# A change to a kernel

A Trainium2 kernel in raw Bass. Each change is traced through the code before it is run; then its result is given, and at the end why.

## The inputs

From the reference program:

~~~python
kernel_name = 'mk_conv_preact_d4_conv_nhwc768_r4_5d7ad4'
~~~

The reference program's inputs, by name, type and shape:

~~~text
x: float32 [8, 32, 32, 192]
L0_conv_w_qkv: float32 [192, 576]
L0_conv_b_qkv: float32 [576]
L0_conv_w_proj: float32 [192, 192]
L0_conv_b_proj: float32 [192]
L0_conv_rel_pos_h: float32 [63, 16]
L0_conv_rel_pos_w: float32 [63, 16]
L1_conv_registers: float32 [16, 192]
L1_conv_qkv_w: float32 [576, 192]
L1_conv_qkv_b: float32 [576]
L1_conv_out_w: float32 [192, 192]
L1_conv_out_b: float32 [192]
L2_conv_qkv_w: float32 [576, 192]
L2_conv_qkv_b: float32 [576]
L2_conv_proj_w: float32 [192, 192]
L2_conv_proj_b: float32 [192]
L2_conv_rel_pos_h: float32 [63, 16]
L2_conv_rel_pos_w: float32 [63, 16]
L3_conv_sin: float32 [32, 32, 16]
L3_conv_cos: float32 [32, 32, 16]
L3_conv_mask: float32 [12, 1024, 1024]
L3_conv_wq: float32 [192, 192]
L3_conv_bq: float32 [192]
L3_conv_wk: float32 [192, 192]
L3_conv_bk: float32 [192]
L3_conv_wv: float32 [192, 192]
L3_conv_bv: float32 [192]
L3_conv_lepe_w: float32 [5, 5, 1, 192]
L3_conv_lepe_b: float32 [192]
L3_conv_wo: float32 [192, 192]
L3_conv_bo: float32 [192]
~~~

## The kernel

This version passes the check below. Parts that the changes do not touch are left out, as marked.

~~~python
from contextlib import ExitStack
import numpy as np
import concourse.bass as bass
from concourse import mybir
ALU = mybir.AluOpType
ACT = mybir.ActivationFunctionType
AX = mybir.AxisListType
F32, BF16 = mybir.dt.float32, mybir.dt.bfloat16
P = 128
IMAGES, SIDE, CHANNELS, HEADS = 8, 32, 192, 12
TOKENS = SIDE * SIDE
DIM = CHANNELS // HEADS
GROUPS = 3
G = HEADS // GROUPS
HALF = CHANNELS // 2
CHUNKS = TOKENS // P
TILES = CHUNKS * G
Q = 32
BANK = 512
SCALE = float(DIM) ** -0.5
WINDOW, REGS = 7, 16
KEYS_W = 4 * P
# ... lines 23 to 26 left out
PAIRS = ((0, 0), (0, 1), (1, 0), (0, 2), (2, 0), (1, 1))
PARTS = 3
def alone(eng):
    eng.nop(nofuse=True)
def normalise_block(nc, sems, name, x_in, xn_out, stream_out, bias, gavg, lepe=None):
    with ExitStack() as ctx:
        def sb(n, shape):
            return ctx.enter_context(nc.sbuf_tensor(f"{name}_{n}", shape, F32))
        def sem(n):
            return sems.enter_context(nc.semaphore(f"{name}_{n}"))
        X = sb("x", [HALF, 2, TOKENS])
# ... lines 38 to 48 left out
        power = sb("power", [HALF, 2])
        rstd = sb("rstd", [HALF, 2])
        ps_g = ctx.enter_context(nc.psum_tensor(f"{name}_psg", [P, BANK], F32))
        loaded_c = sem("loaded_c")
        loaded_x = sem("loaded_x")
        stored_xn = sem("stored_xn")
        stored_st = sem("stored_st")
# ... lines 56 to 62 stand in the diff
        if lepe:
            VP = sb("vpad", [HALF, 2, PAD, PAD])
            CV = sb("conv", [HALF, 2, TOKENS])
            wv_sb = sb("wv", [HALF, 2, CHANNELS])
            bv_sb = sb("bv", [HALF, 2])
            lw_sb = sb("lw", [HALF, 2, TAPS * TAPS])
            lb_sb = sb("lb", [HALF, 2])
            wo_sb = sb("wo", [HALF, 2, CHANNELS])
            ps_v = ctx.enter_context(nc.psum_tensor(f"{name}_psv", [P, 4, BANK], F32))
# ... lines 72 to 78 left out
        DVE_STEPS = 11
# ... lines 80 to 82 left out
        def _(sp):
            sp.dma_start(bias_sb[:], bias).then_inc(loaded_c, 16)
            sp.dma_start(gavg_sb[:], gavg).then_inc(loaded_c, 16)
            if lepe:
                for dst, src in ((wv_sb, "wv"), (bv_sb, "bv"), (lw_sb, "lw"), (lb_sb, "lb"), (wo_sb, "wo")):
                    sp.dma_start(dst[:], lepe[src]).then_inc(loaded_c, 16)
# ... lines 89 to 96 left out
            sp.wait_ge(stored_xn, 16 * IMAGES)
            sp.wait_ge(stored_st, 16 * IMAGES)
        @block.vector
        def _(eng):
            if lepe:
                nc.vector.memset(VP[:], 0.0).then_inc(pad_set, 1)
            with eng.Fori(0, IMAGES) as b:
                base = b * DVE_STEPS
                eng.wait_ge(loaded_x, 16 * b + 16)
                for m in range(2):
                    for h in range(2):
                        nc.vector.bn_stats(stats[:, m, h, :], X[:, m, h * BANK:(h + 1) * BANK]).then_inc(dve, 1)
                eng.wait_ge(dve, base + 4)
# ... lines 110 to 112 left out
                eng.wait_ge(dve, base + 6)
                nc.vector.tensor_tensor(sq[:], mv[:, :, 0], mv[:, :, 0], ALU.mult).then_inc(dve, 1)
                nc.vector.tensor_copy(me[:, :, 0], mv[:, :, 0]).then_inc(dve, 1)
                eng.wait_ge(dve, base + 8)
                nc.vector.tensor_tensor(me[:, :, 1], sq[:], mv[:, :, 1], ALU.add).then_inc(dve, 1)
                eng.wait_ge(averaged, b + 1)
                nc.vector.tensor_copy(gm[:], ps_g[0:HALF, 0:4].rearrange("p (a b) -> p a b", a=2)).then_inc(dve, 1)
                eng.wait_ge(dve, base + 10)
                nc.vector.tensor_tensor(gsq[:], gm[:, :, 0], gm[:, :, 0], ALU.mult).then_inc(dve, 1)
# ... lines 122 to 128 stand in the diff
                if lepe:
                    eng.wait_ge(v_padded, 2 * b + 2)
                    for k in range(TAPS * TAPS):
                        dy, dx = divmod(k, TAPS)
                        for m in range(2):
                            n = NT * b + 2 * k + m
                            src = VP[:, m, dy:dy + SIDE, dx:dx + SIDE]
                            dst = CV[:, m, :].rearrange("p (a b) -> p a b", a=SIDE)
                            if k == 0:
                                ins = nc.vector.tensor_scalar(dst, src, lw_sb[:, m, 0:1], lb_sb[:, m:m + 1],
# ... lines 139 to 146 left out
                    for m in range(2):
                        nc.vector.tensor_tensor(ST[:, m, :], ps_v[0:HALF, 2 * m:2 * m + 2, :].rearrange("p a b -> p (a b)"),
                                                ST[:, m, :], ALU.add).then_inc(st_added, 1)
# ... lines 150 to 152 left out
        def _(pe):
            pe.wait_ge(loaded_c, 16 * consts)
            with pe.Fori(0, IMAGES) as b:
# ... lines 156 to 158 left out
                if lepe:
                    pe.wait_ge(xn_ready, 2 * b + 2)
                    for m in range(2):
                        for t in range(2):
                            for k in range(2):
                                last = nc.tensor.matmul(ps_v[0:HALF, 2 * m + t, :], wv_sb[:, k, m * HALF:(m + 1) * HALF],
                                                        XN[:, k, t * BANK:(t + 1) * BANK], start=k == 0, stop=k == 1)
                    last.then_inc(v_ready, 1)
                    pe.wait_ge(taps, NT * b + NT)
                    pe.wait_ge(v_padded, 2 * b + 2)
                    for m in range(2):
                        for t in range(2):
                            for k in range(2):
                                last = nc.tensor.matmul(ps_v[0:HALF, 2 * m + t, :], wo_sb[:, k, m * HALF:(m + 1) * HALF],
                                                        CV[:, k, t * BANK:(t + 1) * BANK], start=k == 0, stop=k == 1)
                    last.then_inc(o_ready, 1)
# ... lines 175 to 177 left out
        def _(act):
# ... lines 179 to 181 left out
            with act.Fori(0, IMAGES) as b:
# ... lines 183 to 185 left out
                if lepe:
                    act.wait_ge(v_ready, b + 1)
                    for m in range(2):
                        nc.scalar.activation(VP[:, m, 2:2 + SIDE, 2:2 + SIDE],
                                             ps_v[0:HALF, 2 * m:2 * m + 2, :].rearrange("p a (y x) -> p (a y) x", x=SIDE),
                                             ACT.Identity, bias=bv_sb[:, m:m + 1]).then_inc(v_padded, 1)
                act.wait_ge(stored_st, 16 * b + 16)
# ... lines 193 to 200 stand in the diff
def need(eng, sem, value, solo=False):
    if isinstance(value, int) and value <= 0:
        return
    eng.wait_ge(sem, value)
    if solo:
        alone(eng)
def attend_block(nc, sems, name, kind, xn, stream, w, ident):
    rel, window, rotary = kind == "rel", kind == "window", kind == "rotary"
    KTOK = TOKENS + (P if window else 0)
    VC = KTOK // P
    KEYS = KEYS_W if window else TOKENS
    SLOTS = 4 if window else 2
    PROBS = 2 if rotary else 4
    PTSLOTS = 1 if rotary else 2
    UNITS = GROUPS * IMAGES
    YS = 1 if rotary else 2
    LAG = 0 if rotary else 1
    WIDTHS = [BANK, BANK] + ([P] if window else [])
    PIECES = len(WIDTHS)
    STARTS = [BANK * i for i in range(PIECES)]
    with ExitStack() as ctx:
        def sb(n, shape, dt=F32):
            return ctx.enter_context(nc.sbuf_tensor(f"{name}_{n}", shape, dt))
        def sem(n):
            return sems.enter_context(nc.semaphore(f"{name}_{n}"))
        S = ctx.enter_context(nc.psum_tensor(f"{name}_S", [P, SLOTS, KEYS], F32))
        PT = ctx.enter_context(nc.psum_tensor(f"{name}_PT", [P, 2, BANK], F32))
        O = ctx.enter_context(nc.psum_tensor(f"{name}_O", [P, BANK], F32))
        M = ctx.enter_context(nc.psum_tensor(f"{name}_M", [P, BANK], F32))
        ident_sb = sb("ident", [P, P])
        wo_sb = sb("wo", [P, CHANNELS])
        wv_sb = sb("wv", [HALF, 2, G * DIM])
        bv_sb = sb("bv", [G * DIM, 1])
        XTOK = BANK if rotary else KTOK
        X = sb("X", [HALF, 2, XTOK])
        PTS = sb("PTS", [P, PTSLOTS, G, KEYS])
        OSB = sb("OSB", [P, BANK])
        Y = sb("Y", [HALF, YS, BANK])
        VT = sb("VT", [G * DIM, BANK])
        V = sb("V", [P, 2, VC, G, DIM])
        PROB = sb("PROB", [P, PROBS, KEYS])
        nmax = sb("nmax", [P, 4])
# ... lines 243 to 268 stand in the diff
            mask_sb = sb("mask", [P, G, CHUNKS, TOKENS])
            cos_sb = sb("cos", [P, BANK])
            sin_sb = sb("sin", [P, BANK])
            sign_sb = sb("sign", [P, 1])
        weights |= {"wv": wv_sb, "bv": bv_sb}
        NW = len(weights)
# ... lines 275 to 283 stand in the diff
            const |= {"sign": (sign_sb[:], w["sign"])}
# ... lines 285 to 299 stand in the diff
        tail_dve, tail_act = sem("tail_dve"), sem("tail_act")
        s_ready = sem("s_ready")
        max_done = sem("max_done")
        exp_done = sem("exp_done")
# ... lines 304 to 307 left out
        wo_loaded = sem("wo_loaded")
        y_stored = [sem(f"y_stored{s}") for s in range(YS)]
        inverted = sem("inverted")
        MASKS = 16 * CHUNKS // 2
        mask_loaded = [sem(f"mask_loaded{h}") for h in range(2)] if rotary else None
# ... lines 313 to 316 left out
        jobs = []
        def job(step, pe, dve=(), act=()):
            jobs.append((step, pe, list(dve), list(act)))
        def project(w_sb, rows, half):
            def run(n, par):
                cols = slice(STARTS[half], STARTS[half] + WIDTHS[half])
                if rotary:
                    cols = slice(0, BANK)
                    if half == 1:
                        nc.tensor.wait_ge(loaded_more, 16 * 3 * (n + 1))
                        alone(nc.tensor)
                for k in range(2):
                    last = nc.tensor.matmul(M[0:rows, 0:cols.stop - cols.start], w_sb[:, k, :], X[:, k, cols],
                                            start=k == 0, stop=k == 1)
                return last
            return run
# ... lines 333 to 335 left out
        def turn_v(half):
            blocks = 4 if half < 2 else 1
            def run(n, par):
                for j in range(blocks):
                    last = nc.tensor.transpose(M[:, 64 * j:64 * j + 64], VT[:, P * j:P * j + P],
                                               ident_sb[0:G * DIM, 0:G * DIM])
                return last
            def place(par):
                return nc.scalar.copy(V[:, par, 4 * half:4 * half + blocks, :, :],
                                      M[:, 0:64 * blocks].rearrange("p (j h d) -> p j h d", h=G, d=DIM))
            return run, place
        def add_v_jobs(step, halves):
            for i, half in enumerate(halves):
# ... lines 349 to 388 stand in the diff
                width = WIDTHS[piece]
                whole_made.append(len(jobs))
                job(step, project(weights["wqk"], P, piece), dve=[
                    ("free", piece),
                    lambda par, width=width: nc.vector.tensor_scalar(
                        whole[:, 0:width], M[:, 0:width], weights["bqk"][:, 0:1], None, ALU.add)])
                add_v_jobs(step + 1, [piece]) if piece < 2 else add_v_jobs(15, [piece])
        if rotary:
            whole_made = []
# ... lines 398 to 413 left out
        NJ = len(jobs)
        count_dve = [sum(callable(f) for f in j[2]) for j in jobs]
        count_act = [len(j[3]) for j in jobs]
        PD, PA = sum(count_dve), sum(count_act)
# ... lines 418 to 431 left out
        def _(sp):
            for dst, src in const.values():
                sp.dma_start(dst, src).then_inc(consts_loaded, 16)
            def load_x(b, half, done):
                if not rotary:
                    sp.dma_start(X[:, :, 0:TOKENS], xn[b]).then_inc(done, 16)
                    return
                cols = slice(half * BANK, (half + 1) * BANK)
                sp.dma_start(X[:], xn[b][:, :, cols]).then_inc(done, 16)
                sp.dma_start(cos_sb[:], w["cos"][:, cols]).then_inc(done, 16)
                sp.dma_start(sin_sb[:], w["sin"][:, cols]).then_inc(done, 16)
            for hg in range(GROUPS):
                def load(hg, b, par, first=False):
                    n = hg * IMAGES + b
# ... lines 446 to 489 stand in the diff
                load(hg, 1, 1)
                with sp.Fori(1, IMAGES // 2) as p:
                    load(hg, 2 * p, 0)
# ... lines 493 to 507 stand in the diff
                    pool.wait_ge(split, base + 2)
                    alone(pool)
                    nc.gpsimd.tensor_copy(mid, rest).then_inc(split, 1)
# ... lines 511 to 540 stand in the diff
            body(1, 1, False, False)
            with eng.Fori(1, UNITS // 2 - 1) as p:
                body(2 * p, 0, False, False)
                body(2 * p + 1, 1, False, False)
            body(UNITS - 2, 0, False, False)
# ... lines 546 to 548 left out
        def _(pe):
            def scores(u, par, tiles):
                todo = []
                need(pe, read_done, TILES * u + tiles[-1] - SLOTS + 1)
                for t in tiles:
# ... lines 554 to 561 stand in the diff
                                     (S[:, s, 3 * P:], QQ[:, g, cols], KK[:, par, g, TOKENS:])])
                    else:
                        todo.append([(S[:, s, h * BANK:(h + 1) * BANK], QQ[:, g, cols],
                                      KK[:, par, g, h * BANK:(h + 1) * BANK]) for h in range(2)])
                    if not rel and t == TILES // 2:
# ... lines 567 to 574 stand in the diff
                pe.wait_ge(exp_done, T + 1)
                for h in range(TURNS):
                    bank = t % 2 if window else h
                    if window:
                        need(pe, evac_act if t % 2 else evac_dve, EVACS * u + t // 2)
                    else:
                        need(pe, evac_act if h else evac_dve, T)
                    alone(pe)
                    for j in range(4):
                        k = BANK * h + P * j
                        last = nc.tensor.transpose(PT[:, bank, P * j:P * j + P], PROB[:, t % PROBS, k:k + P], ident_sb[:])
                    last.then_inc(turned, 1)
            def output(u, par, c):
# ... lines 588 to 592 left out
                alone(pe)
                k0 = min(max(c - 1, 0), CHUNKS - 3)
                blocks = [(k0 + j, j) for j in range(3)] + [(CHUNKS, 3)] if window else [(j, j) for j in range(CHUNKS)]
                for i, (vj, j) in enumerate(blocks):
                    for g in range(G):
                        last = nc.tensor.matmul(O[Q * g:Q * g + DIM, P * (c % 4):P * (c % 4) + P], V[:, par, vj, g, :],
                                                PTS[:, c % PTSLOTS, g, P * j:P * j + P],
                                                start=i == 0, stop=i == len(blocks) - 1)
                last.then_inc(pv_done, 1)
# ... lines 602 to 608 stand in the diff
            def tail(n, half, which, before):
                before()
                if which == 0:
                    pe.wait_ge(tail_dve, 4 * n + 2 * half + 1)
                    alone(pe)
                    for cc in range(4):
                        last = nc.tensor.matmul(M[:, P * cc:P * cc + P],
                                                inverse_wide[:, G * cc:G * cc + G, :].rearrange("p g x -> p (g x)"),
                                                ident_sb[:], start=True, stop=True)
                else:
                    if which == 1:
                        pe.wait_ge(tail_dve, 4 * n + 2 * half + 2)
                        if half == 0:
                            pe.wait_ge(wo_loaded, 16 * n + 16)
                    m = which - 1
                    last = nc.tensor.matmul(M[0:HALF, :], wo_sb[:, m * HALF:(m + 1) * HALF],
                                            OSB[:], start=True, stop=True)
# ... lines 626 to 640 stand in the diff
                before = (lambda: prep_out(pe, 0, NJ - 1)) if first else (lambda: tail_out(pe, u - 1, 0, 2))
                for t in range(TILES):
                    if t + SLOTS < TILES:
                        scores(u, par, [t + SLOTS])
                    turn(u, t)
                    if t % 4 == LAG:
                        if t >= 4:
                            output(u, par, t // 4 - 1)
                        elif not first:
                            output(u - 1, 1 - par, CHUNKS - 1)
                    if t in TAIL_AFTER and not first:
                        half, which = TAIL_AFTER[t]
                        tail(u - 1, half, which, before)
                        before = lambda half=half, which=which: tail_out(pe, u - 1, half, which)
                    if t in job_at and not last:
                        j = job_at[t]
                        prep(u + 1, 1 - par, j, before)
                        before = lambda j=j: prep_out(pe, u + 1, j)
                    if t in TAIL_AT:
                        half, which = TAIL_AT[t]
                        tail(u, half, which, before)
                        before = lambda half=half, which=which: tail_out(pe, u, half, which)
            def epilogue():
                n = UNITS - 1
                output(n, 1, CHUNKS - 1)
                before = lambda: tail_out(pe, n, 0, 2)
                for half, which in TAIL_AFTER.values():
                    tail(n, half, which, before)
                    before = lambda half=half, which=which: tail_out(pe, n, half, which)
            pairs(pe, prologue, body, epilogue)
        @block.vector
        def _(eng):
            def scale_k(n):
# ... lines 674 to 676 left out
                last.then_inc(w_scaled, 1)
            def prep(n, par, j):
                if not jobs[j][2]:
                    return
                eng.wait_ge(prep_ready, NJ * n + j + 1)
                done = sum(count_dve[:j])
                for f in jobs[j][2]:
                    if f == "wait":
                        eng.wait_ge(prep_dve, PD * n + done)
# ... lines 686 to 688 left out
                    else:
                        f(par).then_inc(prep_dve, 1)
                        done += 1
            def invert(n, half):
                eng.wait_ge(exp_done, TILES * n + 16 * half + 16)
# ... lines 694 to 697 left out
            def tail(n, half, which):
# ... lines 699 to 702 left out
                nc.vector.tensor_tensor(OSB[:], M[:], OSB[:], ALU.mult).then_inc(tail_dve, 1)
            def row_max(u, t):
                c, g = divmod(t, G)
                T = TILES * u + t
                eng.wait_ge(s_ready, T + 1)
                if rel:
                    nc.vector.tensor_reduce(nmax[:, t % 4:t % 4 + 1], S[:, t % SLOTS, :], AX.X, ALU.max,
                                            negate=True).then_inc(max_done, 1)
                    return
                need(eng, turned, TURNS * (T - PROBS + 1))
                if window:
                    add = mask_sb[:, 0 if c == 0 else 2 if c == CHUNKS - 1 else 1, :]
                else:
                    add = mask_sb[:, g, c, :]
                    if g == 0 and c % (CHUNKS // 2) == 0:
                        eng.wait_ge(mask_loaded[c // (CHUNKS // 2)], MASKS * (u + 1))
                alone(eng)
                nc.vector.tensor_tensor_reduce(out=PROB[:, t % PROBS, :], in0=S[:, t % SLOTS, :], in1=add, scale=-1.0,
                                               scalar=BIG, op0=ALU.add, op1=ALU.min,
                                               accum_out=nmax[:, t % 4:t % 4 + 1]).then_inc(max_done, 1)
            def evacuate(u, t):
                if window and t % 2:
                    return
                c, g = divmod(t, G)
                eng.wait_ge(turned, TURNS * (TILES * u + t) + 1)
                if g == 0:
# ... lines 729 to 737 stand in the diff
            def body(u, par, first, last):
                for t in range(SLOTS):
                    if t < 2 or window:
                        row_max(u, t)
                for t in range(TILES):
                    if not rotary and t + SLOTS < TILES:
# ... lines 744 to 750 stand in the diff
                    if t - 1 in job_at and not last:
                        prep(u + 1, 1 - par, job_at[t - 1])
                    if t - 1 in TAIL_AT:
                        tail(u, *TAIL_AT[t - 1])
# ... lines 755 to 757 left out
                    if rotary and t + 2 < TILES:
# ... lines 759 to 765 left out
        def _(act):
            def prep(n, par, j):
                if not jobs[j][3]:
                    return
                act.wait_ge(prep_ready, NJ * n + j + 1)
                for f in jobs[j][3]:
                    f(par).then_inc(prep_act, 1)
            def tail(n, half, which):
# ... lines 774 to 778 left out
                nc.scalar.copy(Y[:, k % YS, :], M[0:HALF, :]).then_inc(tail_act, 1)
            def exponential(u, t):
                T = TILES * u + t
                act.wait_ge(max_done, T + 1)
                if rel:
                    need(act, turned, TURNS * (T - PROBS + 1))
                src = S[:, t % SLOTS, :] if rel else PROB[:, t % PROBS, :]
                nc.scalar.activation(PROB[:, t % PROBS, :], src, ACT.Exp, bias=nmax[:, t % 4:t % 4 + 1],
                                     scale=1.0 if rel else -1.0, accum_out=sums[:, t:t + 1]).then_inc(exp_done, 1)
            def evacuate(u, t):
# ... lines 789 to 791 left out
                act.wait_ge(turned, TURNS * (TILES * u + t + 1))
# ... lines 793 to 795 left out
                nc.scalar.copy(PTS[:, c % PTSLOTS, g, k0:k0 + BANK], PT[:, 1, :]).then_inc(evac_act, 1)
            def outputs(u, half):
                act.wait_ge(pv_done, CHUNKS * u + 4 * half + 4)
                nc.scalar.copy(OSB[:], O[:]).then_inc(o_out, 1)
# ... lines 800 to 849 left out
def _layouts(inp):
# ... lines 851 to 860 left out
    wo = {0: inp["L0_conv_w_proj"], 1: inp["L1_conv_out_w"].T, 2: inp["L2_conv_proj_w"].T, 3: inp["L3_conv_wo"].T}
    bo = {0: inp["L0_conv_b_proj"], 1: inp["L1_conv_out_b"], 2: inp["L2_conv_proj_b"], 3: inp["L3_conv_bo"]}
    for i in range(4):
# ... lines 864 to 868 left out
        def by(b):
            return b.reshape(GROUPS, G * DIM)
        p = f"L{i}_"
        a[p + "wv"], a[p + "bv"] = _by_group(wv), by(bv)[:, :, None]
        a[p + "wo"] = _spread_heads(wo[i].T.reshape(CHANNELS, GROUPS, G * DIM).transpose(1, 0, 2)).transpose(0, 2, 1)
        a[p + "bo"] = bo[i].reshape(2, HALF).T
        if i in (0, 2):
            a[p + "wqk"] = np.concatenate([_by_group(wq), _by_group(wk)], axis=-1)
# ... lines 877 to 895 stand in the diff
                    a[p + "w" + n] = np.concatenate([_by_group(turned(wq)), _by_group(turned(wk))], axis=-1)
                    a[p + "b" + n] = np.concatenate([by(turned(bq)), by(turned(bk))], axis=-1)[:, :, None]
        if i == 1:
            regs = np.zeros((CHANNELS, P), f)
            regs[:, 0:REGS] = inp["L1_conv_registers"].T
            a[p + "regs"] = _halves(regs)
            mask = np.full((P, 3, KEYS_W), -1e30, f)
            for n, c, k0 in ((0, 0, 0), (1, 1, 0), (2, CHUNKS - 1, CHUNKS - 3)):
                q, k = P * c + np.arange(P), P * k0 + np.arange(3 * P)
# ... lines 905 to 932 left out
~~~

## The check

Each version is built for the chip and then run in the instruction-level simulator with its race detector on. The run must end, and the outputs must be finite and agree with the reference within bounds. A version can fail by a data race, a semaphore race, a deadlock, NaN or inf, wrong values, a read of memory that it has not written, or a refusal by the build. The simulator fills memory that was never written with NaN and refuses most reads of bytes that still belong to an earlier tile. The race detector takes semaphore waits and drains, with what follows from them, as order. Queue order serves between TensorE's matmuls and transposes, except in the row-tile case below; on another engine it does not order a compute instruction's write after an earlier compute instruction's read, whatever the distance. It also counts as data races, when nothing orders them, two engines on one PSUM bank and 32-partition quadrant, reads included; two matmuls from different row tiles of one tiling mode into one bank and quadrant; and two Pool instructions in which different Q7 cores both read or both write the same 16 partitions, the cores being counted from each operand's start partition. A wait on an engine's compute instruction covers its earlier compute instructions. Most reads of SBUF or PSUM bytes last written under another tensor's name are refused, padding included.

## Change 1, to the kernel above

~~~diff
--- before.py
+++ after.py
@@ -56,7 +56,6 @@
         power_set = sem("power_set")
         dve = sem("dve")
         averaged = sem("averaged")
-        exponent_set = sem("exponent_set")
         powered = sem("powered")
         xn_ready = sem("xn_ready")
         st_ready = sem("st_ready")
@@ -122,7 +121,7 @@
                 eng.wait_ge(dve, base + 11)
                 nc.vector.scalar_tensor_tensor(out=var[:], in0=gm[:, :, 1], scalar=GN_EPS, in1=gsq[:],
                                                op0=ALU.add, op1=ALU.subtract).then_inc(power_set, 1)
-                eng.wait_ge(powered, b + 1)
+                eng.wait_ge(powered, b + 2)
                 for m in range(2):
                     nc.vector.tensor_scalar(XN[:, m, :], X[:, m, :], gm[:, m, 0:1], rstd[:, m:m + 1],
                                             ALU.subtract, ALU.mult).then_inc(xn_ready, 1)
@@ -193,8 +192,8 @@
                 alone(act)
         @block.gpsimd
         def _(pool):
-            nc.gpsimd.memset(power[:], -0.5).then_inc(exponent_set, 1)
-            pool.wait_ge(exponent_set, 1)
+            nc.gpsimd.memset(power[:], -0.5).then_inc(powered, 1)
+            pool.wait_ge(powered, 1)
             with pool.Fori(0, IMAGES) as b:
                 pool.wait_ge(power_set, b + 1)
                 nc.gpsimd.tensor_tensor(rstd[:], var[:], power[:], ALU.pow).then_inc(powered, 1)
@@ -243,26 +242,26 @@
         sums = sb("sums", [P, TILES])
         inverse = sb("inverse", [P, TILES // 2])
         inverse_wide = sb("inverse_wide", [P, TILES // 2, Q])
+        KK = sb("KK", [P if rel else DIM * len(PAIRS), 2, G, KTOK], BF16)
         if rel:
-            QQ = sb("QQ", [3 * Q, 2, G, TOKENS])
-            KK = sb("KK", [3 * Q, 2, G, 2, BANK])
-            QK = sb("QK", [P, TOKENS])
+            QQ = sb("QQ", [P, 2, 2, G, TOKENS], BF16)
+            QREL = sb("QREL", [P, 2, G, TOKENS], BF16)
+            KREL = sb("KREL", [P, TOKENS], BF16)
             QC = sb("QC", [DIM, G, TOKENS])
-            tab_h = sb("tab_h", [DIM, 2, SIDE, Q])
+            RHW = sb("RHW", [2 * Q, G, TOKENS])
+            RP = sb("RP", [2 * Q, PARTS, G, TOKENS], BF16)
+            tab_h = sb("tab_h", [DIM, 2 * SIDE - 1])
             tab_w = sb("tab_w", [DIM, 2 * SIDE - 1])
-            weights = {"wqk": sb("wqk", [HALF, 2, P]), "bqk": sb("bqk", [P, 1])}
-            scaled = [(weights["wqk"][:, :, 64:]), (weights["bqk"][64:, :])]
         else:
             QQ = sb("QQ", [DIM * len(PAIRS), G, TOKENS], BF16)
-            KK = sb("KK", [DIM * len(PAIRS), 2, G, KTOK], BF16)
-            whole = sb("whole", [P, BANK])
-            split_parts = sb("split_parts", [P, PARTS, BANK], BF16)
-            parts = nc.dram_tensor(f"{name}_parts", (2, PARTS, P, KTOK), BF16).ap()
-            weights = {}
-            for n in ["qk"] + (["qkr"] if rotary else []):
-                weights["w" + n] = sb("w" + n, [HALF, 2, P])
-                weights["b" + n] = sb("b" + n, [P, 1])
-            scaled = [(t[:, :, 64:] if n[0] == "w" else t[64:, :]) for n, t in weights.items()]
+        whole = sb("whole", [P, BANK])
+        split_parts = sb("split_parts", [P, PARTS, BANK], BF16)
+        parts = nc.dram_tensor(f"{name}_parts", (2, PARTS, P, KTOK), BF16).ap()
+        weights = {}
+        for n in ["qk"] + (["qkr"] if rotary else []):
+            weights["w" + n] = sb("w" + n, [HALF, 2, P])
+            weights["b" + n] = sb("b" + n, [P, 1])
+        scaled = [(t[:, :, 64:] if n[0] == "w" else t[64:, :]) for n, t in weights.items()]
         if window:
             mask_sb = sb("mask", [P, 3, KEYS_W])
         if rotary:
@@ -275,9 +274,7 @@
         const = {"ident": (ident_sb[:], ident)}
         if rel:
             const |= {"tab_h": (tab_h[:], w["tab_h"]), "tab_w": (tab_w[:], w["tab_w"])}
-            for g in range(G):
-                for par in range(2):
-                    const[f"onehot{g}{par}"] = (KK[:, par, g, :, :], w["onehot"])
+            const |= {"ones": (PROB[:, 0, :], w["ones"]), "ones_rel": (PROB[:, 1, :], w["ones_rel"])}
         if window:
             const |= {"mask": (mask_sb[:], w["mask"]), "regs": (X[:, :, TOKENS:], w["regs"])}
         if rotary:
@@ -285,15 +282,19 @@
         consts_loaded = sem("consts_loaded")
         loaded = sem("loaded")
         w_scaled = sem("w_scaled")
+        PREPARED = 1 + (1 + 2 * G if rel else 0)
         loaded_more = sem("loaded_more") if rotary else None
-        prepared = sem("prepared")
         moved = sem("moved") if rel else None
+        rel_moved = sem("rel_moved") if rel else None
+        REL_MOVES = 8
+        split = sem("split")
+        parts_stored = sem("parts_stored")
+        k_loaded = sem("k_loaded")
+        QK_LOADS = len(PAIRS) * (3 if rel else 1)
         if not rel:
-            split = sem("split")
-            parts_stored = sem("parts_stored")
-            k_loaded = sem("k_loaded")
             q_loaded = [sem(f"q_loaded{h}") for h in range(2)]
-        SPLIT_STEPS = 4
+        SPLIT_STEPS, REL_STEPS = 4, 3 * G if rel else 0
+        UNIT_STEPS = SPLIT_STEPS * PIECES + REL_STEPS
         prep_ready = sem("prep_ready")
         prep_dve, prep_act = sem("prep_dve"), sem("prep_act")
         tail_ready = sem("tail_ready")
@@ -349,40 +350,44 @@
                 job(step + 2 * i, project(wv_sb, G * DIM, half), act=[v_out(half)])
                 run, place = turn_v(half)
                 job(step + 2 * i + 1, run, act=[place])
+        def free_whole(n, piece):
+            before = UNIT_STEPS * n + SPLIT_STEPS * piece - (REL_STEPS if piece == 0 else 0)
+            need(nc.vector, split, before, solo=True)
+            if rel:
+                need(nc.vector, moved, 16 * G * (PIECES * n + piece), solo=True)
         if rel:
-            for half in range(2):
-                job(7 + half, project(weights["wqk"], P, half), dve=[
-                    lambda par, half=half: nc.vector.tensor_scalar(
-                        QK[:, half * BANK:(half + 1) * BANK], M[:], weights["bqk"][:, 0:1], None, ALU.add)])
-            add_v_jobs(9, range(2))
+            whole_made = []
+            for piece, step in enumerate((1, 4)):
+                whole_made.append(len(jobs))
+                job(step, project(weights["wqk"], P, piece), dve=[
+                    ("free", piece),
+                    lambda par: nc.vector.tensor_scalar(whole[:], M[:], weights["bqk"][:, 0:1], None, ALU.add)])
             def relative(r):
                 def run(n, par):
                     if r == 0:
-                        need(nc.tensor, moved, 16 * 3 * G * (n + 1))
+                        nc.tensor.wait_ge(moved, 16 * G * PIECES * (n + 1))
                     alone(nc.tensor)
                     for il in range(4):
                         i, out = 4 * r + il, M[:, il * P:il * P + P]
                         by_row, by_col = QC[:, :, SIDE * i:SIDE * i + SIDE], QC[:, :, i:TOKENS:SIDE]
-                        table = tab_w[:, SIDE - 1 - i:2 * SIDE - 1 - i]
-                        nc.tensor.matmul(out[0:Q, :], tab_h[:, 0, i, :], by_row, start=True, stop=True)
-                        nc.tensor.matmul(out[Q:2 * Q, :], table, by_col, start=True, stop=True)
-                        last = nc.tensor.matmul(out[2 * Q:3 * Q, :], tab_h[:, 1, i, :], by_row, start=True, stop=True)
+                        lines = slice(SIDE - 1 - i, 2 * SIDE - 1 - i)
+                        nc.tensor.matmul(out[0:Q, :], tab_h[:, lines], by_row, start=True, stop=True)
+                        last = nc.tensor.matmul(out[Q:2 * Q, :], tab_w[:, lines], by_col, start=True, stop=True)
                     return last
                 def put(copy, quadrant):
                     def run(par):
                         rows = slice(Q * quadrant, Q * quadrant + Q)
                         src = M[rows].rearrange("p (i h x) -> p i h x", h=G, x=SIDE)
                         order = "p h (x i) -> p i h x" if quadrant == 1 else "p h (i x) -> p i h x"
-                        dst = QQ[rows, par].rearrange(order, **({"i": SIDE} if quadrant == 1 else {"x": SIDE}))
-                        return copy(dst[:, 4 * r:4 * r + 4, :, :], src)
+                        to = RHW[rows].rearrange(order, **({"i": SIDE} if quadrant == 1 else {"x": SIDE}))
+                        return copy(to[:, 4 * r:4 * r + 4, :, :], src)
                     return run
-                job(13 + r, run, dve=[put(nc.vector.tensor_copy, 0), put(nc.vector.tensor_copy, 1)],
-                    act=[put(nc.scalar.copy, 2)])
+                job(7 + r, run, dve=[put(nc.vector.tensor_copy, 0)], act=[put(nc.scalar.copy, 1)])
             for r in range(8):
                 relative(r)
-        if not rel:
-            def free_whole(n, piece):
-                need(nc.vector, split, SPLIT_STEPS * (PIECES * n + piece), solo=True)
+            add_v_jobs(15, range(2))
+            for g in range(G):
+                jobs[-G + g][3].append(lambda par, g=g: nc.scalar.copy(RP[:, 0, g, :], RHW[:, g, :]))
         if window:
             whole_made = []
             for piece, step in enumerate((7, 11, 14)):
@@ -446,44 +451,54 @@
                     for nm, dst in weights.items():
                         sp.dma_start(dst[:], w[nm][hg]).then_inc(loaded, 16)
                     load_x(b, 0, loaded)
+                    for piece in range(PIECES):
+                        if rotary and piece == 1:
+                            sp.wait_ge(prep_ready, NJ * n + NJ // 2)
+                            alone(sp)
+                            load_x(b, 1, loaded_more)
+                        cols = slice(STARTS[piece], STARTS[piece] + WIDTHS[piece])
+                        if rel:
+                            sp.wait_ge(prep_dve, PD * n + sum(count_dve[:whole_made[piece] + 1]))
+                            alone(sp)
+                            for g in range(G):
+                                sp.dma_start(QC[:, g, cols], whole[DIM * g:DIM * g + DIM, :]).then_inc(moved, 16)
+                        sp.wait_ge(split, UNIT_STEPS * n + SPLIT_STEPS * (piece + 1))
+                        alone(sp)
+                        sp.dma_start(parts[par, :, :, cols].rearrange("s r t -> r s t"),
+                                     split_parts[:, :, 0:WIDTHS[piece]]).then_inc(parts_stored, 16)
+                    sp.wait_ge(parts_stored, 16 * PIECES * (n + 1))
+                    alone(sp)
+                    for i, (_, part) in enumerate(PAIRS):
+                        sp.dma_start(KK[DIM * i:DIM * i + DIM, par], parts[par, part, G * DIM:, :].rearrange(
+                            "(g c) t -> c g t", c=DIM)).then_inc(k_loaded, 16)
                     if rel:
-                        sp.wait_ge(prep_dve, PD * n + 2)
+                        for v in range(2):
+                            for i, (part, _) in enumerate(PAIRS):
+                                sp.dma_start(QQ[DIM * i:DIM * i + DIM, par, v], parts[par, part, 0:G * DIM, :].rearrange(
+                                    "(g c) t -> c g t", c=DIM)).then_inc(k_loaded, 16)
+                        sp.wait_ge(split, UNIT_STEPS * (n + 1))
                         alone(sp)
-                        for g in range(G):
-                            q_rows, k_rows = QK[DIM * g:DIM * g + DIM, :], QK[64 + DIM * g:64 + DIM * g + DIM, :]
-                            sp.dma_start(QC[:, g, :], q_rows).then_inc(moved, 16)
-                            sp.dma_start(KK[0:DIM, par, g, 0, :], k_rows[:, 0:BANK]).then_inc(moved, 16)
-                            sp.dma_start(KK[2 * Q:2 * Q + DIM, par, g, 1, :], k_rows[:, BANK:]).then_inc(moved, 16)
-                    else:
-                        for piece in range(PIECES):
-                            if rotary and piece == 1:
-                                sp.wait_ge(prep_ready, NJ * n + NJ // 2)
-                                alone(sp)
-                                load_x(b, 1, loaded_more)
-                            cols = slice(STARTS[piece], STARTS[piece] + WIDTHS[piece])
-                            sp.wait_ge(split, SPLIT_STEPS * (PIECES * n + piece + 1))
-                            alone(sp)
-                            sp.dma_start(parts[par, :, :, cols].rearrange("s r t -> r s t"),
-                                         split_parts[:, :, 0:WIDTHS[piece]]).then_inc(parts_stored, 16)
-                        sp.wait_ge(parts_stored, 16 * PIECES * (n + 1))
-                        alone(sp)
-                        for i, (_, part) in enumerate(PAIRS):
-                            sp.dma_start(KK[DIM * i:DIM * i + DIM, par], parts[par, part, G * DIM:, :].rearrange(
-                                "(g c) t -> c g t", c=DIM)).then_inc(k_loaded, 16)
-                        for half in range(2):
-                            cols = slice(half * BANK, (half + 1) * BANK)
-                            need(sp, s_ready, TILES * (n - 1) + TILES // 2 * (half + 1), solo=True)
-                            for i, (part, _) in enumerate(PAIRS):
-                                sp.dma_start(QQ[DIM * i:DIM * i + DIM, :, cols],
-                                             parts[par, part, 0:G * DIM, cols].rearrange("(g c) t -> c g t", c=DIM)
-                                             ).then_inc(q_loaded[half], 16)
-                            if rotary and first:
-                                for c in range(half * CHUNKS // 2, (half + 1) * CHUNKS // 2):
-                                    need(sp, max_done, TILES * (n - 1) + G * (c + 1))
-                                    sp.dma_start(mask_sb[:, :, c, :], w["mask"][hg, c]).then_inc(mask_loaded[half], 16)
-                            elif rotary:
-                                sp.wait_ge(mask_loaded[half], MASKS * n)
-                                sp.sem_inc(mask_loaded[half], MASKS)
+                        for v in range(2):
+                            for part in range(2):
+                                to = 96 + DIM * part
+                                sp.dma_start(QQ[to:to + DIM, par, v], RP[DIM * v:DIM * v + DIM, part]).then_inc(rel_moved, 16)
+                        for part in range(PARTS):
+                            sp.dma_start(QREL[Q * part:Q * part + Q, par], RP[Q:2 * Q, part]).then_inc(rel_moved, 16)
+                        sp.dma_start(QREL[96:P, par], RP[0:Q, 2]).then_inc(rel_moved, 16)
+                    for half in range(0 if rel else 2):
+                        cols = slice(half * BANK, (half + 1) * BANK)
+                        need(sp, s_ready, TILES * (n - 1) + TILES // 2 * (half + 1), solo=True)
+                        for i, (part, _) in enumerate(PAIRS):
+                            sp.dma_start(QQ[DIM * i:DIM * i + DIM, :, cols],
+                                         parts[par, part, 0:G * DIM, cols].rearrange("(g c) t -> c g t", c=DIM)
+                                         ).then_inc(q_loaded[half], 16)
+                        if rotary and first:
+                            for c in range(half * CHUNKS // 2, (half + 1) * CHUNKS // 2):
+                                need(sp, max_done, TILES * (n - 1) + G * (c + 1))
+                                sp.dma_start(mask_sb[:, :, c, :], w["mask"][hg, c]).then_inc(mask_loaded[half], 16)
+                        elif rotary:
+                            sp.wait_ge(mask_loaded[half], MASKS * n)
+                            sp.sem_inc(mask_loaded[half], MASKS)
                     sp.wait_ge(prep_ready, NJ * n + NJ)
                     alone(sp)
                 load(hg, 0, 0, first=True)
@@ -493,15 +508,18 @@
                     load(hg, 2 * p + 1, 1)
         @block.gpsimd
         def _(pool):
-            def split_unit(n):
+            def split_pieces(n):
                 for piece in range(PIECES):
                     width = WIDTHS[piece]
                     rest, hi, mid, lo = (whole[:, 0:width], *(split_parts[:, i, 0:width] for i in range(PARTS)))
-                    base = SPLIT_STEPS * (PIECES * n + piece)
+                    base = UNIT_STEPS * n + SPLIT_STEPS * piece
                     need(pool, parts_stored, 16 * (PIECES * n + piece), solo=True)
                     pool.wait_ge(prep_dve, PD * n + sum(count_dve[:whole_made[piece] + 1]))
                     alone(pool)
                     nc.gpsimd.tensor_copy(hi, rest).then_inc(split, 1)
+                    if rel:
+                        pool.wait_ge(moved, 16 * G * (PIECES * n + piece + 1))
+                        alone(pool)
                     pool.wait_ge(split, base + 1)
                     alone(pool)
                     nc.gpsimd.tensor_tensor(rest, rest, hi, ALU.subtract).then_inc(split, 1)
@@ -511,30 +529,55 @@
                     pool.wait_ge(split, base + 3)
                     alone(pool)
                     nc.gpsimd.tensor_tensor(lo, rest, mid, ALU.subtract).then_inc(split, 1)
-            def store_outputs(hg, b):
+            def split_relative(n):
+                for g in range(G):
+                    pool.wait_ge(prep_act, PA * n + PA - 2 * (G - 1 - g))
+                    alone(pool)
+                    base = UNIT_STEPS * n + SPLIT_STEPS * PIECES + 3 * g
+                    rest, (hi, mid, lo) = RHW[:, g, :], (RP[:, i, g, :] for i in range(PARTS))
+                    nc.gpsimd.tensor_tensor(mid, rest, hi, ALU.subtract).then_inc(split, 1)
+                    pool.wait_ge(split, base + 1)
+                    alone(pool)
+                    nc.gpsimd.tensor_tensor(rest, rest, hi, ALU.subtract).then_inc(split, 1)
+                    pool.wait_ge(split, base + 2)
+                    alone(pool)
+                    nc.gpsimd.tensor_tensor(lo, rest, mid, ALU.subtract).then_inc(split, 1)
+            def store_outputs(hg, b, half):
                 u = hg * IMAGES + b
-                pool.dma_start(wo_sb[:], w["wo"][hg]).then_inc(wo_loaded, 16)
-                for k in range(4):
-                    half, m = divmod(k, 2)
+                if half == 0:
+                    pool.dma_start(wo_sb[:], w["wo"][hg]).then_inc(wo_loaded, 16)
+                for m in range(2):
+                    k = 2 * half + m
                     pool.wait_ge(tail_act, 4 * u + k + 1)
                     alone(pool)
                     pool.dma_start(stream[b][:, m, half * BANK:(half + 1) * BANK], Y[:, k % YS, :],
                                    accum_op=ALU.add).then_inc(y_stored[k % YS], 16)
-                for done in y_stored:
-                    pool.wait_ge(done, 64 // YS * (u + 1))
-                alone(pool)
-            if not rel:
-                split_unit(0)
-                split_unit(1)
+                if half == 1:
+                    for done in y_stored:
+                        pool.wait_ge(done, 64 // YS * (u + 1))
+                    alone(pool)
+            def unit(hg, b):
+                n = hg * IMAGES + b + 2
+                store_outputs(hg, b, 0)
+                if rel:
+                    split_pieces(n)
+                    store_outputs(hg, b, 1)
+                    split_relative(n)
+                else:
+                    store_outputs(hg, b, 1)
+                    split_pieces(n)
+            for n in range(2):
+                split_pieces(n)
+                if rel:
+                    split_relative(n)
             for hg in range(GROUPS):
                 last = hg == GROUPS - 1
                 with pool.Fori(0, IMAGES - 2 if last else IMAGES) as b:
-                    store_outputs(hg, b)
-                    if not rel:
-                        split_unit(hg * IMAGES + b + 2)
+                    unit(hg, b)
                 if last:
-                    store_outputs(hg, IMAGES - 2)
-                    store_outputs(hg, IMAGES - 1)
+                    for b in range(IMAGES - 2, IMAGES):
+                        for half in range(2):
+                            store_outputs(hg, b, half)
         def pairs(eng, prologue, body, epilogue):
             prologue()
             body(0, 0, True, False)
@@ -554,8 +597,10 @@
                     c, g = divmod(t, G)
                     s, cols = t % SLOTS, slice(P * c, P * c + P)
                     if rel:
-                        todo.append([(S[:, s, h * BANK:(h + 1) * BANK], QQ[:, par, g, cols], KK[:, par, g, h, :])
-                                     for h in range(2)])
+                        halves = [slice(h * BANK, (h + 1) * BANK) for h in range(2)]
+                        todo.append([m for h, keys in enumerate(halves) for m in (
+                            (S[:, s, keys], QQ[:, par, h, g, cols], KK[:, par, g, keys], True, False),
+                            (S[:, s, keys], QREL[:, par, g, cols], KREL[:, keys], False, True))])
                     elif window:
                         k0 = P * min(max(c - 1, 0), CHUNKS - 3)
                         todo.append([(S[:, s, 0:3 * P], QQ[:, g, cols], KK[:, par, g, k0:k0 + 3 * P]),
@@ -567,8 +612,9 @@
                         pe.wait_ge(q_loaded[1], 16 * len(PAIRS) * (u + 1))
                 alone(pe)
                 for one in todo:
-                    for i in range(2):
-                        last = nc.tensor.matmul(*one[i], start=True, stop=True)
+                    for out_, q_, k_, *ends in one:
+                        start, stop = ends or (True, True)
+                        last = nc.tensor.matmul(out_, q_, k_, start=start, stop=stop)
                     last.then_inc(s_ready, 1)
             def turn(u, t):
                 T = TILES * u + t
@@ -602,7 +648,7 @@
             def prep(n, par, j, before):
                 before()
                 if j == 0:
-                    pe.wait_ge(w_scaled, n + 1)
+                    pe.wait_ge(w_scaled, PREPARED + n + 1)
                     pe.wait_ge(loaded, 16 * LOADS * (n + 1))
                 alone(pe)
                 jobs[j][1](n, par).then_inc(prep_ready, 1)
@@ -626,15 +672,18 @@
                 last.then_inc(tail_ready, 1)
             def prologue():
                 pe.wait_ge(consts_loaded, 16 * len(const))
-                pe.wait_ge(prepared, 1)
+                pe.wait_ge(w_scaled, PREPARED)
                 for j in range(NJ):
                     prep(0, 0, j, (lambda j=j: prep_out(pe, 0, j - 1)) if j else (lambda: None))
             def body(u, par, first, last):
                 prep_out(pe, u, NJ - 1)
-                if not rel:
-                    pe.wait_ge(k_loaded, 16 * len(PAIRS) * (u + 1))
+                pe.wait_ge(k_loaded, 16 * QK_LOADS * (u + 1))
+                alone(pe)
+                if rel:
+                    pe.wait_ge(rel_moved, 16 * REL_MOVES * (u + 1))
+                else:
                     pe.wait_ge(q_loaded[0], 16 * len(PAIRS) * (u + 1))
-                    alone(pe)
+                alone(pe)
                 scores(u, par, range(2))
                 if SLOTS == 4:
                     scores(u, par, range(2, 4))
@@ -729,9 +778,13 @@
                     need(eng, pv_done, CHUNKS * u + c - PTSLOTS + 1)
                 nc.vector.tensor_copy(PTS[:, c % PTSLOTS, g, 0:BANK], PT[:, 0, :]).then_inc(evac_dve, 1)
             def prologue():
-                nc.vector.memset(O[:], 0.0).then_inc(prepared, 1)
-                if not rel:
-                    eng.wait_ge(consts_loaded, 16 * len(const))
+                nc.vector.memset(O[:], 0.0).then_inc(w_scaled, 1)
+                eng.wait_ge(consts_loaded, 16 * len(const))
+                if rel:
+                    nc.vector.tensor_copy(KREL[:], PROB[:, 1, :]).then_inc(w_scaled, 1)
+                    for p in range(2):
+                        for g in range(G):
+                            nc.vector.tensor_copy(KK[96:P, p, g, :], PROB[96:P, 0, :]).then_inc(w_scaled, 1)
                 scale_k(0)
                 for j in range(NJ):
                     prep(0, 0, j)
@@ -744,7 +797,7 @@
                         row_max(u, t + SLOTS)
                     if t == 1 and not first:
                         invert(u - 1, 1)
-                    if t == 5 and not last:
+                    if t == (0 if rel else 5) and not last:
                         scale_k(u + 1)
                     if t - 1 in TAIL_AFTER and not first:
                         tail(u - 1, *TAIL_AFTER[t - 1])
@@ -877,19 +930,12 @@
             a[p + "bqk"] = np.concatenate([by(bq), by(bk)], axis=-1)[:, :, None]
             rh = inp[f"L{i}_conv_rel_pos_h"][::-1].T
             rw = inp[f"L{i}_conv_rel_pos_w"][::-1].T
-            tab = np.zeros((DIM, 2, SIDE, Q), f)
-            for v in range(2):
-                for row in range(SIDE):
-                    tab[:, v, row, 0:DIM] = np.eye(DIM, dtype=f)
-                    k = SIDE - 1 - row + DIM * v
-                    tab[:, v, row, DIM:] = rh[:, k:k + DIM]
-            a[p + "tab_h"], a[p + "tab_w"] = tab, rw
-            key = np.arange(BANK)
-            one = np.zeros((3 * Q, 2, BANK), f)
-            one[DIM + key // SIDE, 0, key] = 1
-            one[2 * Q + DIM + key // SIDE, 1, key] = 1
-            one[Q + key % SIDE, :, key] = 1
-            a[p + "onehot"] = one
+            a[p + "tab_h"], a[p + "tab_w"] = rh, rw
+            key, line = np.arange(TOKENS)[None, :], np.arange(Q)[:, None]
+            by_row, by_col = (key // SIDE == line).astype(f), (key % SIDE == line).astype(f)
+            a[p + "ones"] = np.concatenate([np.zeros((96, TOKENS), f),
+                                            (key // SIDE % DIM == line % DIM).astype(f)])
+            a[p + "ones_rel"] = np.concatenate([by_col, by_col, by_col, by_row])
         else:
             for n, turned in (("qk", lambda t: t), ("qkr", _turn_pairs)):
                 if n == "qk" or i == 3:
~~~

### Trace

1. The hunks in order.
 - Normalise: `exponent_set` goes. The Pool memset increments `powered`, and DVE waits `b + 2`.
 - Attention buffers for rel: KK, QQ, QREL, KREL, RHW, RP, `whole`, `split_parts` and DRAM `parts`; `tab_h` shrinks.
 - Consts: "ones" and "ones_rel" go into PROB slots 0 and 1.
 - Semaphores: `rel_moved` is new, `split`, `parts_stored` and `k_loaded` now exist for rel, `prepared` becomes `w_scaled` with PREPARED.
 - Jobs: `free_whole`, rel steps 1, 4, 7-14, 15-18, and RP copies appended to the last four.
 - SP load, Pool split and store order, PE scores and waits, DVE prologue, `scale_k` at t 0, host tables.

2. `powered`: the memset gives 1 and Pool waits 1. The pow of trip b gives b+2, so b=0 needs 2 and b=7 needs 9. One engine makes all the increments, and the first is waited on. No earlier value can meet the DVE wait.

3. `w_scaled`: memset of O 1, KREL 1, KK[96:P] 2*4=8, total 10. PREPARED = 1+1+8 = 10. `scale_k(0)` makes 11 and PE waits 10+0+1. Non-rel: 1, then 2. All increments are DVE's, so the counts agree.

4. SBUF space per partition for rel. Kept: ident 512, wo 768, wv 512, bv 4, X 8192, PTS 32768, OSB 2048, Y 4096, VT 2048, V 4096, PROB 16384, small 208, inverse_wide 2048, sum 73684. New set: KK 16384, QQ 32768, QREL 16384, KREL 2048, QC 16384, RHW 16384, RP 24576, tables 504, whole 2048, split_parts 3072, weights 1028, sum 131580. Total 205264 B against about 208 KiB usable by the Trainium skill's SBUF page. It fits, with about 7,500 B over. PSUM stays S 4, PT 2, O 1, M 1 banks. Semaphores: each rel block gains four, while `prepared` and `exponent_set` go from every block of their kinds.

5. Who writes the new operands first? KK rows 0-95 come from six DMAs of 16 rows, and rows 96-127 from the DVE copies. QQ rows 0-95 come from parts, 96-111 from RP part 0, 112-127 from part 1, for both v. QREL rows 0-95 are the three column parts and 96-127 the row lo part. KREL is written whole. PE waits `k_loaded` 16*18*(u+1): 6+12=18 DMAs. `rel_moved` is 4+3+1=8, equal to REL_MOVES. No row is left unwritten.

6. Is the sum right? KREL's rows are by_col three times and by_row once, matching QREL. "ones" rows 96+ match `key//SIDE % 16`; QQ's v is the key half h, so half 1 takes RHW lines 16-31. Table index 31-i+j is the one used for the old column table and equals the old row formula. The matmul pair runs start True/stop False, then False/True, in one bank, with no other group between. K is scaled and QC is copied from unscaled q rows. Algebra closes.

7. PROB as const staging: does an exp overwrite it too soon? ACT waits `max_done`, from a DVE instruction issued after the prologue copies. A wait on that instruction covers them.

8. `whole` in rel, UNIT_STEPS = 8+12 = 20. Unit 0 piece 0 needs -12, skipped. Piece 1 needs split 4 and moved 64. Unit 1 piece 0 needs split 8 and moved 128; unit 23 piece 0 needs 468 and 2944. Pool makes hi, then waits `moved` 64*(2n+piece+1) before it rewrites `rest`, so QC's DMA has read the original. Four DMAs per piece give 64. The next piece's DMAs cannot start earlier, because the DVE write they follow waits for these.

9. `split_relative`: the last four jobs are the V jobs, each with two ACT functions. For g=0 the wait is PA*n+PA-6, for g=3 PA*n+PA; each is exactly the end of its RP hi copy. Then mid = rest-hi, rest -= hi, lo = rest-mid, with waits base+1 and base+2. Lo of g and mid of g+1 may both be in flight, but base+1 needs both increments. SP's wait for 20n+8 could be met near mid of g=0, yet that comes later on the same strict queue and covers lo of piece 1. All Pool operands start at partition 0, so cores match.

10. RHW and RP are single-buffered: can unit n+1 overwrite them? SP issues the RP DMAs after split 20*(n+1). PE waits `rel_moved` 128*(n+1) before any prep(n+1), and DVE and ACT wait `prep_ready` of that prep. Every reader is closed. The ACT copy of RHW also reads DVE's rows 0-31. Job 10's `prep_ready` comes after `prep_out` of job 9; that helper's body is left out, but it is the printed gate for reuse of M.

11. QQ and KK[par] for unit n were read by scores of n-2. SP first waits `prep_dve` of unit n, hence a PE job after those scores. `parts[par]` follows the same chain through `k_loaded`.

12. M: the two relative matmuls write quadrants 0 and 1. DVE reads quadrant 0 while ACT reads quadrant 1 of one bank; the Trainium skill's PSUM page says different quadrants do not collide.

13. Deadlock? PE at t=1 wants `scale_k(u+1)`; DVE reaches t=0 after `row_max(u,2)`, whose scores PE issued at t=0. At step 4 DVE waits for Pool's piece 0 of unit n; Pool has only store half 0 of n-2 before it. The epilogue leaves only TAIL_AFTER, starting behind `tail_out(...,0,2)`, so half 0 is finished in body(n-2). Store half 1 and `split_relative(n)` follow, and need tails of body(n-1) and the job at t=18.

14. `wo_loaded` for unit u is issued only after `split_relative(u+1)`, hence after job 18 in body(u). PE asks for it at half 0, which 1. Output of chunk 3 is at t=17, and which 0 precedes which 1, needing invert, O's copy and a DVE round. TAIL_AT's values are left out; at a shared t the job goes first. The order leans safe, not shown in full. The last two stores have no split after them, and Pool's splits end at n=16+5+2=23.

15. Remaining doubt: the hidden tail positions and `prep_out`. The riskiest new access is the in-place `rest` subtraction against the QC DMA, closed by `pool.wait_ge(moved, 16 * G * (PIECES * n + piece + 1))`. The counts match everywhere they could be formed, so a pass is expected.

Verdict before the run: it passes the check (chance of passing: 83 in 100).

### Result

The version passed the check.

## Why change 1 passed

A near version failed with a data race:

~~~text
PsumBankConflict: PSUM bank conflict (core 0): Activation READ(a0_M) and the earlier DVE READ(a0_M) both use PSUM bank 7, partitions 0-31, and nothing orders them: the earlier instruction is DVE instruction #127 and engine Activation is only synchronized with DVE instructions through #126.
Prior Instruction I-8506 : DVE TensorCopy wait:S[a0_prep_ready]>=3 out=[dt.float32@a0_RHW_set:[[4096, 32], [32, 4], [1024, 4], [1, 32]]] in=[dt.float32@a0_M_set:[[512, 32], [1, 512]]]  update:S[a0_prep_dve]++1
[cut]
~~~

From that version to this one (the hunks that bear on the fault; 3 others are left out):

~~~diff
--- before.py
+++ after.py
@@ -375,18 +375,18 @@
                         last = nc.tensor.matmul(out[Q:2 * Q, :], tab_w[:, lines], by_col, start=True, stop=True)
                     return last
-                def put(copy, quadrant, dst):
+                def put(copy, quadrant):
                     def run(par):
                         rows = slice(Q * quadrant, Q * quadrant + Q)
                         src = M[rows].rearrange("p (i h x) -> p i h x", h=G, x=SIDE)
                         order = "p h (x i) -> p i h x" if quadrant == 1 else "p h (i x) -> p i h x"
-                        to = dst[rows].rearrange(order, **({"i": SIDE} if quadrant == 1 else {"x": SIDE}))
+                        to = RHW[rows].rearrange(order, **({"i": SIDE} if quadrant == 1 else {"x": SIDE}))
                         return copy(to[:, 4 * r:4 * r + 4, :, :], src)
                     return run
-                high = RP[:, 0]
-                job(7 + r, run, dve=[put(nc.vector.tensor_copy, 0, RHW), put(nc.vector.tensor_copy, 1, RHW)],
-                    act=[put(nc.scalar.copy, 0, high), put(nc.scalar.copy, 1, high)])
+                job(7 + r, run, dve=[put(nc.vector.tensor_copy, 0)], act=[put(nc.scalar.copy, 1)])
             for r in range(8):
                 relative(r)
             add_v_jobs(15, range(2))
+            for g in range(G):
+                jobs[-G + g][3].append(lambda par, g=g: nc.scalar.copy(RP[:, 0, g, :], RHW[:, g, :]))
         if window:
             whole_made = []
~~~

The easiest place to break was the evacuation of the relative products from `M`. DVE and ACT both start on the same `prep_ready`, with nothing ordering one against the other. The check counts two engines on one bank and 32-partition quadrant as a race, reads included; the check states this, and the Trainium skill's PSUM page gives the same hardware rule and lets different quadrants of one bank be accessed together.

The line that holds is `job(7 + r, run, dve=[put(nc.vector.tensor_copy, 0)], act=[put(nc.scalar.copy, 1)])`: DVE reads partitions 0-31 and ACT reads 32-63.

The near version gave both engines both quadrants: `dve` held `put(..., 0, RHW)` and `put(..., 1, RHW)`, and `act` held the same quadrants into `high`. Its message names ACT and DVE both reading `a0_M`, bank 7, partitions 0-31. The printed DVE instruction is a TensorCopy into `a0_RHW` at `prep_ready` 3, the first relative job.

Here the high part of `RP` is no longer read from `M`. It comes from `nc.scalar.copy(RP[:, 0, g, :], RHW[:, g, :])`, appended to the four V jobs, so it is in SBUF and behind a later `prep_ready`.

The trace in hindsight. The forecast was right. Step 12 decided the risk that the near version shows, and step 10 covered the later copy from `RHW`. Step 8 is false in "unit 23 piece 0 needs 468 and 2944": the split value is 20*23 + 0 - 12 = 448; 2944 is right. Its conclusion stands. Step 10 leans on the unseen body of `prep_out`; steps 13 and 14 lean on the unseen values of `TAIL_AT` and `TAIL_AFTER`. The pass settles these doubts for the simulator: no deadlock over `wo_loaded`, and no race on `RHW`. It settles nothing about the chip. Step 15 ranks the in-place subtraction on `whole` as riskiest; no run here shows what removing its `moved` wait would do.

To carry over. When a change splits the evacuation of one PSUM bank between DVE and ACT on the same semaphore, list the 32-partition quadrants each engine reads and check that they are disjoint, or that a wait orders the two. If a second copy is moved to an SBUF source instead, check that its wait covers every engine that wrote that source.
